# A change to a kernel

A Trainium2 kernel in raw Bass. Each change is traced through the code before it is run; then its result is given, and at the end why.

## The inputs

From the reference program:

~~~python
kernel_name = 'mk_gnn_resnorm_d2_gnn_r8_7e9587'
~~~

The reference program's inputs, by name, type and shape:

~~~text
x: float32 [12500, 96]
src: int32 [212500]
dst: int32 [212500]
edge_attr_96: float32 [212500, 96]
L0_gnn_W: float32 [96, 96]
L0_gnn_b: float32 [96]
L1_gnn_Wq: float32 [96, 96]
L1_gnn_bq: float32 [96]
L1_gnn_Wk: float32 [96, 96]
L1_gnn_bk: float32 [96]
L1_gnn_We: float32 [96, 96]
L1_gnn_be: float32 [96]
L1_gnn_Wv: float32 [96, 96]
L1_gnn_bv: float32 [96]
~~~

## The kernel

This version passes the check below. Parts that the changes do not touch are left out, as marked.

~~~python
from contextlib import ExitStack
import concourse.bass as bass
from concourse import mybir
from concourse.alu_op_type import AluOpType as ALU
FP32 = mybir.dt.float32
I32 = mybir.dt.int32
ACT = mybir.ActivationFunctionType
AX = mybir.AxisListType
DVE_ENGINE = mybir.EngineType.DVE
PE_ENGINE = mybir.EngineType.PE
POOL_ENGINE = mybir.EngineType.Pool
ACT_ENGINE = mybir.EngineType.Activation
SP_ENGINE = mybir.EngineType.SP
P = 128
NODES, EDGES, D, HEADS = 12500, 212500, 96, 8
HD = D // HEADS
NT = -(-NODES // P)
# ... lines 18 to 21 left out
PLAIN = 44
E0 = PLAIN * G * P
RUN = -(-(EDGES - E0) // P)
PADR = RUN * P - (EDGES - E0)
BLK = 11
CAP = BLK * P
# ... lines 28 to 34 stand in the diff
FULL = -(-NT // CT) - 1
NC = FULL + min(2, NT - FULL * CT)
PER = -(-(CN * EDGES) // (NODES * G * P))
# ... lines 38 to 42 left out
W0 = 2 * D
# ... lines 44 to 46 left out
RE = 4
# ... lines 48 to 53 left out
KV = D + W1
# ... lines 55 to 59 left out
def first_tile(c):
    return c * CT if c <= FULL else NT - 1
# ... lines 62 to 67 left out
WIDE = {"turn": 1, "copy": 2, "out": 3, "stats": 4, "root": 4, "norm": 6, "turn_x1": 7, "copy_x1": 7, "project": 8,
        "evict": 8, "turn1": 2, "quot1": 2, "stats1": 3, "norm1": 5, "root1": 5}
NEAR = {"turn": 0, "copy": 0, "out": 1, "stats": 2, "root": 1, "norm": 3, "turn_x1": 3, "copy_x1": 2, "project": 3,
        "evict": 3, "turn1": 1, "quot1": 1, "stats1": 2, "norm1": 3, "root1": 3}
def last0(c):
    if c == NC - 1:
        return NG0 - 1
    edge = (min(CN * (c + 1), (NT - 1) * P) * EDGES) // NODES
    at = edge // (G * P)
    if edge > E0:
# ... lines 78 to 87 stand in the diff
    return last_group(c) + (WIDE if c < FULL - 1 else NEAR)[name]
def build(nc, x, src_pt, dst_pt, first, run_src_in, run_dst_in, run_first_in, ids, edge_t, w0, wqkv, we, out):
    ctx = ExitStack()
    with ctx:
        def sb(name, shape, dt=FP32):
            return ctx.enter_context(nc.sbuf_tensor(name, shape, dt))
        def ps(name, shape, dt=FP32):
            return ctx.enter_context(nc.psum_tensor(name, shape, dt))
        def sem(name):
            return ctx.enter_context(nc.semaphore(name))
# ... lines 98 to 102 left out
        x1 = sb("x1", [P, NT, D])
        sums0 = sb("sums0", [P, SLOTS * W0])
        sums1 = sb("sums1", [W1, SW])
        rows = sb("rows", [P, R1, G, KV])
        src_i = sb("src_i", [P, NG * G], I32)
        rel = sb("rel", [P, NG, G])
        lane = sb("lane", [P, NG0, G])
        src_c = sb("src_c", [P, NC0 * G], I32)
        own = sb("own", [P, CT, W0])
# ... lines 112 to 118 stand in the diff
        worst = sb("worst", [P, 1])
        top2 = sb("top2", [1, 1])
        flag2 = sb("flag2", [1, 1], I32)
        base = sb("base", [P, NG], I32)
        slot = sb("slot", [1, NG], I32)
        halves = sb("halves", [1, NG0, 2], I32)
        done_to = sb("done_to", [P, (NG // PER + 2) * PER], I32)
# ... lines 126 to 130 left out
        late = sb("late", [P, RE * 2 * D + 2 * G * D + 2 * G * W1 + 2 * CT * D])
        score = sb("score", [P, 2, G, HEADS])
        merged = sb("merged", [P, CT, D])
        mt = sb("mt", [D + 1, CN])
        x1t = sb("x1t", [D + 1, CN])
        qkv = sb("qkv", [P, 2, CT, D + KV])
        ys = sb("ys", [P, CT, D])
# ... lines 138 to 145 left out
        ident = sb("ident", [P, P])
        zeros = sb("zeros", [P, 3 * D])
        ones = sb("ones", [1, P])
        w0_sb = sb("w0_sb", [D + 1, D])
        wqkv_sb = sb("wqkv_sb", [D + 1, D + KV])
# ... lines 151 to 161 left out
        prod = late[:, ends[1]:ends[2]].rearrange("p (a b c) -> p a b c", b=G, c=D)
        vals = late[:, ends[2]:ends[3]].rearrange("p (a b c) -> p a b c", b=G, c=W1)
        outs = late[:, ends[3]:ends[4]].rearrange("p (a b c) -> p a b c", b=CT, c=D)
        spread = qkv[:, :, :, :].rearrange("p a b c -> p (a b c)")
        beside = rows[:, :, :, :].rearrange("p a b c -> p (a b c)")[:, R0 * G * D:R0 * G * D + RUN]
        run_dst = late[:, RUN:2 * RUN + 1].bitcast(I32)
        packed = late[:, 0:RUN].bitcast(I32)
# ... lines 169 to 179 stand in the diff
        base_f = spread[0:1, RUN + 64 + NG0:RUN + 64 + NG0 + NC0]
        ahead0 = ahead[0:1, 0:NG0]
        xr = rows[:, :, :, :].rearrange("p a b c -> p (a b c)")[:, 0:R0 * G * D].rearrange(
            "p (a b c) -> p a b c", b=G, c=D)
        dst_i = qkv[:, :, :, :].rearrange("p a b c -> p (a b c)")[:, 0:NG * G].bitcast(I32)
        line = qkv[0:1, :, :, :].rearrange("p a b c -> p (a b c)")
        e_ids = line[:, 0:2 * P].bitcast(I32)
        e_state, e_row, e_diff, e_query, e_proj, e_prod = (
            line[:, lo:hi] for lo, hi in ((3 * D, 6 * D), (6 * D, 6 * D + KV), (9 * D, 11 * D), (11 * D, 12 * D),
# ... lines 189 to 191 left out
        banks = ps("banks", [P, 8, 512])
        ps_sum0 = [banks[:, b, 0:W0] for b in range(2)]
# ... lines 194 to 205 stand in the diff
        ps_q = [banks[:, 2 + b, 0:G * D] for b in range(2)]
        ps_t = banks[:, 4, 0:2 * P]
        ps_sum1 = [banks[0:W1, 5 + b, 0:WIN] for b in range(2)]
        ps_iota = [banks[:, 5 + b, WIN:2 * WIN] for b in range(2)]
        ps_exp = [banks[:, 5 + b, 2 * WIN:2 * WIN + G * HEADS].rearrange("p (a b) -> p a b", b=HEADS)
                  for b in range(2)]
        ps_z = banks[:, 7, 0:CT * W1].rearrange("p (a b) -> p a b", b=W1)
# ... lines 213 to 226 left out
        s_runs = sem("s_runs")
        s_packed = sem("s_packed")
        s_turned = sem("s_turned")
        s_list = sem("s_list")
# ... lines 231 to 245 left out
        s_add = sem("s_add")
# ... lines 247 to 252 left out
        s_mt = sem("s_mt")
        s_yx = sem("s_yx")
# ... lines 255 to 260 left out
        s_norm = sem("s_norm")
        s_xtr = sem("s_xtr")
        s_x1t = sem("s_x1t")
        s_qkv = sem("s_qkv")
        s_ev = sem("s_ev")
        s_kvw = [sem(f"s_kvw{b}") for b in range(2)]
        s_qrw = [sem(f"s_qrw{b}") for b in range(2)]
        s_pad = sem("s_pad")
        s_row1 = [sem(f"s_row1_{r}") for r in range(R1)]
        s_ea = [sem(f"s_ea{r}") for r in range(RE)]
# ... lines 271 to 334 left out
        def ring(c):
            return (first_tile(c) % SLOTS) * P
        def slots(c, n):
            lo = (first_tile(c) % SLOTS) * W0
            return sums0[:, lo:lo + n * W0].rearrange("p (k c) -> p k c", c=W0)
        block = ctx.enter_context(nc.Block())
        @block.sync
        def _(sp):
            def store_tables(c):
                b, n = c % 2, tiles_of_chunk(c)
                sp.wait_ge(s_ev, first_tile(c) + n)
# ... lines 346 to 351 stand in the diff
                b, n = c % 2, tiles_of_chunk(c)
                sp.wait_ge(s_y2, c + 1)
                sp.dma_start(out[:, first_tile(c):first_tile(c) + n, :], outs[:, b, 0:n, :]).then_inc(s_out[b], 16)
            def tables_written():
                for b in range(2):
                    sp.wait_ge(s_kvw[b], 16 * ((NC + 1 - b) // 2))
                    sp.wait_ge(s_qrw[b], 16 * ((NC + 1 - b) // 2))
            sp.dma_start(src_i[:, 0:R0 * G], src_pt[:, 0:R0 * G]).then_inc(s_src[0], 16)
            sp.dma_start(dst_i[:, :], dst_pt).then_inc(s_dst, 16)
            sp.dma_start(base[:, :], first.to_broadcast([P, NG])).then_inc(s_dst, 16)
# ... lines 362 to 365 left out
            sp.dma_start(w0_sb[:, :], w0).then_inc(s_w, 16)
            sp.dma_start(wqkv_sb[:, 0:2 * D], wqkv[:, 0:2 * D]).then_inc(s_w, 16)
# ... lines 368 to 370 left out
            sp.dma_start(run_dst[:, :], run_dst_in).then_inc(s_runs, 16)
            sp.dma_start(packed[:, :], run_src_in).then_inc(s_runs, 16)
            sp.dma_start(run_first[:, :], run_first_in.to_broadcast([P, P])).then_inc(s_runs, 16)
            sp.wait_ge(s_init, 1)
            sp.dma_start(query[NT * P:NT * P + P, :], zeros[:, 0:D]).then_inc(s_pad, 16)
            def edge_by_edge(gathers, s_edge, s_loaded, s_done, s_stored, state, new_state, before_tile=None):
                with sp.Fori(0, NG) as g:
                    for k in range(G):
# ... lines 379 to 384 left out
                        with sp.Fori(0, P) as u:
# ... lines 386 to 389 left out
                            for to, table, which in gathers:
                                sp.dma_start(to, table[bass.ds(rows_of[which], 1), :]).then_inc(s_loaded, 16)
# ... lines 392 to 431 left out
            with sp.If(unequal(sp, SP_ENGINE)):
                flat0 = state0.rearrange("(k p) c -> p k c", p=P)
                flat1 = state1.rearrange("(k p) c -> p k c", p=P)
                sp.dma_start(flat0, zeros[:, :].unsqueeze(1).to_broadcast([P, NT, 3 * D])).then_inc(s_prep, 16)
                sp.dma_start(flat1, zeros[:, 0:W1].unsqueeze(1).to_broadcast([P, NT, W1])).then_inc(s_prep, 16)
# ... lines 437 to 447 left out
                def project(g, k):
# ... lines 449 to 467 left out
            for b in range(2):
                sp.wait_ge(s_out[b], 16 * ((NC + 1 - b) // 2))
        @block.gpsimd
        def _(pool):
            pool.iota(iota_i[:, :], pattern=[[1, P]], base=0, channel_multiplier=0).then_inc(s_const, 1)
            pool.memset(ident[:, :], 1.0).then_inc(s_const, 1)
# ... lines 474 to 504 left out
            with pool.If(1 - unequal(pool, POOL_ENGINE)):
                pool.wait_ge(s_list, 1)
# ... lines 507 to 509 left out
                for b in range(2):
                    pool.wait_ge(s_kvw[b], 16 * ((NC + 1 - b) // 2))
# ... lines 512 to 524 left out
        def _(pe):
            pe.wait_ge(s_const, 4)
            pe.wait_ge(s_both, 2)
            for j in range(2):
                last = nc.tensor.transpose(ps_misc[0:1, j * P:(j + 1) * P], both[:, j:j + 1], ident[:, :])
            last.then_inc(s_flat, 1)
            pe.wait_ge(s_top, 1)
            pe.wait_ge(s_init, 1)
            nc.tensor.matmul(ps_misc[:, 2 * P:2 * P + 1], ones[:, :], top1[:, 2:3], start=True,
# ... lines 534 to 550 stand in the diff
                if c:
                    pe.wait_ge(s_x1t, c)
                for u in range(tiles_of_chunk(c)):
                    last = nc.tensor.transpose(ps_xt[:, u * P:(u + 1) * P], x1[:, first_tile(c) + u, :], ident[:, :])
                last.then_inc(s_xtr, 1)
            def project_nodes(c):
                pe.wait_ge(s_x1t, c + 1)
                for u in range(tiles_of_chunk(c)):
# ... lines 559 to 566 stand in the diff
                    pe.wait_ge(s_fold1, c // RINGC)
                if c:
                    pe.wait_ge(s_quot, c)
                for u in range(tiles_of_chunk(c)):
                    lo = ring(c) + u * P
                    last = nc.tensor.transpose(ps_z[:, u, :], sums1[:, lo:lo + P], ident[0:W1, 0:W1])
# ... lines 573 to 579 left out
                last.then_inc(s_sum, 1)
            with pe.If(1 - irregular(pe, PE_ENGINE)):
# ... lines 582 to 589 stand in the diff
                    nc.tensor.matmul(ps_base, ones[:, :], base_f, start=True, stop=True).then_inc(s_based, 1)
                def turn_worst():
                    pe.wait_ge(s_worst, 1)
# ... lines 593 to 599 stand in the diff
                    if g == 39:
                        turn_worst()
                pe.nop(nofuse=True)
            with pe.If(1 - unequal(pe, PE_ENGINE)):
                def node_stages(at):
                    for c in range(NC):
                        if stage0(c, "turn") == at:
# ... lines 607 to 611 left out
                        if stage0(c, "project") == at:
                            project_nodes(c)
                for g in range(PLAIN, NG0):
                    sum_rows(g)
                    node_stages(g - 1)
                for at in range(NG0 - 1, NG0 + 9):
                    node_stages(at)
# ... lines 619 to 625 stand in the diff
                    for u in range(tiles_of_group(g)):
                        last = nc.tensor.matmul(ps_e[b][:, u * D:(u + 1) * D], ea[:, r, u, :], we_sb[:, :],
# ... lines 628 to 687 left out
        def _(act):
            def copy_merged(c):
                n = tiles_of_chunk(c) * P
# ... lines 691 to 697 stand in the diff
                if c:
                    act.wait_ge(s_norm, c)
                nc.scalar.activation(std[:, 0:n], inv[:, 0:n], ACT.Sqrt).then_inc(s_std, 1)
            def copy_turned(c):
                n = tiles_of_chunk(c) * P
                act.wait_ge(s_xtr, c + 1)
                if c:
                    act.wait_ge(s_qkv, first_tile(c))
                nc.scalar.copy(x1t[0:D, 0:n], ps_xt[:, 0:n]).then_inc(s_x1t, 1)
            def copy_projected(c, n):
                if c >= 2:
                    act.wait_ge(s_kvw[c % 2], 16 * (c // 2))
                    act.wait_ge(s_qrw[c % 2], 16 * (c // 2))
# ... lines 711 to 717 stand in the diff
                nc.scalar.activation(std[:, 0:n], inv[:, 0:n], ACT.Sqrt).then_inc(s_std1, 1)
            act.wait_ge(s_init, 1)
# ... lines 720 to 737 left out
            with act.If(1 - unequal(act, ACT_ENGINE)):
                def own_terms(c):
# ... lines 740 to 742 left out
                    nc.scalar.activation(own[:, 0:n, D:W0], x1[:, first_tile(c):first_tile(c) + n, :],
                                         ACT.Relu).then_inc(s_ownr, 1)
                    act.wait_ge(s_ownr, c + 1)
                    nc.scalar.activation(own[:, 0:n, 0:D], own[:, 0:n, D:W0], ACT.Exp,
# ... lines 747 to 753 stand in the diff
                        if stage0(c, "root") == at:
                            root(c)
                        if stage0(c, "copy_x1") == at:
                            copy_turned(c)
                        if stage0(c, "evict") == at:
                            copy_projected(c, tiles_of_chunk(c) - (c == NC - 1))
# ... lines 760 to 765 left out
                def copy_onehot(g):
                    act.wait_ge(s_tr1, g + 1)
                    nc.scalar.copy(onehot_t[:, g % 2, :, :].rearrange("p a b -> p (a b)"), ps_t).then_inc(s_oht, 1)
# ... lines 769 to 785 left out
            with act.If(unequal(act, ACT_ENGINE)):
# ... lines 787 to 794 left out
                with act.Fori(0, NG * G) as t:
                    act.wait_ge(s_proj, t + 1)
                    nc.scalar.copy(prod[:, 0, 0, :], ps_e[0][:, 0:D]).then_inc(s_pcp, 1)
# ... lines 798 to 804 left out
        def _(dve):
            chain = [0]
            def link(ins):
                chain[0] += 1
                ins.then_inc(s_dve, 1)
                dve.wait_ge(s_dve, chain[0])
# ... lines 811 to 824 left out
            V.memset(every[:, :, D:W0], 0.0).then_inc(s_zero, 1)
# ... lines 826 to 838 left out
            late = shift + last_group(FULL) + 1
# ... lines 840 to 858 left out
            V.tensor_reduce(both[:, 1:2], lim[:, :], AX.X, ALU.max).then_inc(s_both, 1)
            def make_onehot0(g):
                n = G
                V.tensor_tensor(onehot[:, g % RO, 0:n, :], ps_lane[(g + 1) % 2].unsqueeze(1).to_broadcast([P, n, P]),
                                lane[:, g, 0:n].unsqueeze(2).to_broadcast([P, n, P]), ALU.is_equal).then_inc(s_oh, 1)
            def make_onehot1(g):
                n = tiles_of_group(g)
                V.tensor_tensor(onehot1[:, g % RO, 0:n, :], ps_iota[g % 2].unsqueeze(1).to_broadcast([P, n, WIN]),
                                rel[:, g, 0:n].unsqueeze(2).to_broadcast([P, n, WIN]), ALU.is_equal).then_inc(s_oh1, 1)
# ... lines 868 to 871 left out
            V.tensor_reduce(both[:, 0:1], xmax[:, :], AX.X, ALU.max).then_inc(s_both, 1)
            dve.wait_ge(s_flat, 1)
            link(V.tensor_reduce(top1[:, 0:2], ps_misc[0:1, 0:2 * P].rearrange("p (a b) -> p a b", b=P), AX.X, ALU.max))
            V.tensor_scalar(top1[:, 2:3], top1[:, 0:1], 0.0, -1.0, ALU.max, ALU.mult).then_inc(s_top, 1)
# ... lines 876 to 879 left out
            def scale_weights():
                dve.wait_ge(s_w, 64)
                V.tensor_scalar(wqkv_sb[:, 0:D], wqkv_sb[:, 0:D], float(HD) ** -0.5, None, ALU.mult).then_inc(s_wi, 1)
            def messages(c):
# ... lines 884 to 892 stand in the diff
                V.tensor_tensor(held, held, weighted, ALU.mult).then_inc(s_ma, 1)
                dve.wait_ge(s_ma, 2 * c + 2)
                V.tensor_tensor(to, held, x1[:, first_tile(c):first_tile(c) + n, :], ALU.add).then_inc(s_msg, 1)
                if first_tile(c) + SLOTS < NT:
                    V.memset(total, TINY)
                    V.memset(weighted, 0.0).then_inc(s_zero, 1)
            def node_stats(c):
                n = tiles_of_chunk(c)
# ... lines 901 to 907 stand in the diff
                last.then_inc(s_bn, 1)
                dve.wait_ge(s_bn, c + 1)
# ... lines 910 to 913 left out
                V.tensor_scalar(inv[:, 0:n], mv[:, 0:n, 1], EPS_LN, None, ALU.add).then_inc(s_ve, 1)
# ... lines 915 to 922 left out
            def quotients(c):
# ... lines 924 to 929 left out
                V.tensor_scalar(zr[:, 0:n, :], z[:, :, :, HD], EPS_Z, None, ALU.add).then_inc(s_zr, 1)
# ... lines 931 to 933 left out
                V.tensor_tensor(ys[:, 0:n, :].rearrange("p k (h d) -> p k h d", d=HD),
                                z[:, :, :, 0:HD],
                                zr[:, 0:n, :].unsqueeze(3).to_broadcast([P, n, HEADS, HD]), ALU.mult).then_inc(s_quot, 1)
                dve.wait_ge(s_quot, c + 1)
                V.tensor_tensor(ys[:, 0:n, :], ys[:, 0:n, :], x1[:, first_tile(c):first_tile(c) + n, :], ALU.add).then_inc(s_res, 1)
            def out_stats(c):
# ... lines 940 to 949 left out
                V.tensor_scalar(inv[:, 0:n], mv[:, 0:n, 1], EPS_LN, None, ALU.add).then_inc(s_ve1, 1)
# ... lines 951 to 960 left out
            def weigh_rows(g):
                b = g % 2
                dve.wait_ge(s_exp, g + 1)
                V.scalar_tensor_tensor(out=ex[:, b, :, D:2 * D], in0=ps_relu[b][:, :, :], scalar=EPS_MSG,
                                       in1=ex[:, b, :, 0:D], op0=ALU.add, op1=ALU.mult).then_inc(s_p, 1)
# ... lines 966 to 970 left out
            def add_rows(g, low, high):
                dve.wait_ge(s_sum, g + 1)
                if g:
                    dve.wait_ge(s_add, g)
                else:
                    dve.wait_ge(s_zero, 1)
                acc = sums0[0:WIN, bass.ds(low, W0)]
                V.tensor_tensor(acc, acc, ps_sum0[g % 2][0:WIN, :], ALU.add)
                acc = sums0[WIN:P, bass.ds(high, W0)]
# ... lines 980 to 1027 stand in the diff
                        lift_movers()
                    if at == 1:
                        leave_others()
                    if at == 2:
                        set_movers(k)
                    if at == 2 and k + 1 < BITS:
                        find_movers(k + 1)
                    if at == 3:
                        lift_movers()
# ... lines 1037 to 1046 stand in the diff
                            last = V.memset(done0[:, last0(c) + 1:hi], CN * (c + 1) if c < FULL else (NT - 1) * P)
# ... lines 1048 to 1075 stand in the diff
                        V.tensor_reduce(bound[0:1, 7:8], ahead0, AX.X, ALU.min)
                        V.tensor_scalar(halves[:, PLAIN:NG0, 1], base0[:, PLAIN:NG0], 7, SLOTS - 1,
                                        ALU.arith_shift_right, ALU.bitwise_and)
                    if g == 35:
                        link(V.tensor_scalar(halves[:, PLAIN:NG0, 0], base0[:, PLAIN:NG0], WIN, None, ALU.add))
                        link(V.tensor_scalar(halves[:, PLAIN:NG0, 0], halves[:, PLAIN:NG0, 0], 7, SLOTS - 1,
# ... lines 1082 to 1090 left out
                    if g == 38:
# ... lines 1092 to 1102 left out
                        V.tensor_reduce(worst[:, :], bound[:, :], AX.X, ALU.max).then_inc(s_worst, 1)
# ... lines 1104 to 1112 left out
                for g in range(PLAIN):
                    weigh_rows(g)
                    if g:
                        if (g - 1) % 2 == 0:
                            ats = slot_values(g - 1)
# ... lines 1118 to 1126 stand in the diff
                ats = slot_values(PLAIN - 2)
                add_rows(PLAIN - 1, ats[2], ats[3])
            with dve.If(irregular(dve, DVE_ENGINE)):
                V.tensor_copy(flag2[:, :], flag[:, :]).then_inc(s_flag2, 1)
            with dve.If(1 - unequal(dve, DVE_ENGINE)):
                def add_own(c, n_added):
                    n = tiles_of_chunk(c)
                    part = own[:, 0:n, 0:D]
                    dve.wait_ge(s_own, c + 1)
                    if c < RINGC:
                        link(V.tensor_tensor(part, part, unlike[:, c * CT:c * CT + n].unsqueeze(2).to_broadcast(
                            [P, n, D]), ALU.mult))
                    link(V.scalar_tensor_tensor(out=own[:, 0:n, D:W0], in0=own[:, 0:n, D:W0], scalar=EPS_MSG,
                                                in1=part, op0=ALU.add, op1=ALU.mult))
                    dve.wait_ge(s_add, n_added)
                    V.tensor_tensor(slots(c, n), slots(c, n), own[:, 0:n, :], ALU.add).then_inc(s_owned, 1)
                    dve.wait_ge(s_owned, c + 1)
                def copy_projected_end():
                    c, u, k = NC - 1, tiles_of_chunk(NC - 1) - 1, NT - 1
                    if c >= 2:
# ... lines 1147 to 1160 stand in the diff
                            node_norm(c)
                for g in range(PLAIN, NG0 + 1):
                    if g < NG0:
                        weigh_rows(g)
                    if g == PLAIN + 1:
# ... lines 1166 to 1178 left out
                def key_products(g):
# ... lines 1180 to 1182 left out
                    V.tensor_tensor(prod[:, b, 0:n, :], rows[:, r, 0:n, 0:D],
                                    ps_q[b][:, 0:n * D].rearrange("p (a b) -> p a b", b=D), ALU.mult).then_inc(s_pk, 1)
                def weigh_values(g):
                    b, r, n = g % 2, g % R1, tiles_of_group(g)
                    dve.wait_ge(s_exp1, g + 1)
                    V.tensor_tensor(vals[:, b, 0:n, :].rearrange("p a (h e) -> p a h e", e=HV),
                                    rows[:, r, 0:n, D:KV].rearrange("p a (h e) -> p a h e", e=HV),
                                    ps_exp[b][:, 0:n, :].unsqueeze(3).to_broadcast([P, n, HEADS, HV]),
                                    ALU.mult).then_inc(s_vals, 1)
                def edge_scores(g):
                    b, n = g % 2, tiles_of_group(g)
                    dve.wait_ge(s_pk, g + 1)
                    V.tensor_tensor(prod[:, b, 0:n, :], prod[:, b, 0:n, :],
                                    ps_e[b][:, 0:n * D].rearrange("p (a b) -> p a b", b=D), ALU.mult).then_inc(s_pe, 1)
                def add_values(g, at):
# ... lines 1198 to 1203 left out
                    V.tensor_tensor(acc, acc, ps_sum1[g % 2], ALU.add).then_inc(s_add1, 1)
                def head_sums(g):
                    b, n = g % 2, tiles_of_group(g)
                    dve.wait_ge(s_pe, g + 1)
                    V.tensor_reduce(score[:, b, 0:n, :], prod[:, b, 0:n, :].rearrange("p a (h d) -> p a h d", d=HD),
                                    AX.X, ALU.add).then_inc(s_red, 1)
# ... lines 1210 to 1218 left out
                def out_stages(at):
                    for c in range(NC):
# ... lines 1221 to 1225 left out
                            out_stats(c)
                        if stage(c, "norm1") == at:
# ... lines 1228 to 1234 stand in the diff
                make_onehot1(0)
                make_onehot1(1)
# ... lines 1237 to 1254 left out
            with dve.If(unequal(dve, DVE_ENGINE)):
# ... lines 1256 to 1258 left out
                with dve.Fori(0, NG * G * P) as n:
                    dve.wait_ge(s_load, n * 32 + 32)
                    V.tensor_scalar(m, m, 0.0, EPS_MSG, ALU.max, ALU.add).then_inc(s_one, 1)
# ... lines 1262 to 1264 left out
                    V.tensor_tensor(e_diff[:, 0:D], top, e_prod, ALU.subtract).then_inc(s_one, 1)
                    V.tensor_tensor(e_diff[:, D:2 * D], m, e_prod, ALU.subtract).then_inc(s_diff, 1)
# ... lines 1267 to 1271 left out
                    V.tensor_tensor(m, m, e_diff[:, D:2 * D], ALU.mult).then_inc(s_one, 1)
                    dve.wait_ge(s_one, n * 5 + 4)
                    V.tensor_tensor(weight, weight, e_diff[:, D:2 * D], ALU.add).then_inc(s_one, 1)
                    V.tensor_tensor(weighted, weighted, m, ALU.add).then_inc(s_new, 1)
# ... lines 1276 to 1284 left out
                dve.wait_ge(s_norm, NC)
                e_score = e_prod[:, 0:HEADS]
                with dve.Fori(0, NG * G * P) as n:
                    dve.wait_ge(s_load1, n * 64 + 64)
                    V.tensor_tensor(e_query, e_query, e_row[:, 0:D], ALU.mult).then_inc(s_one1, 1)
                    dve.wait_ge(s_one1, n * 4 + 1)
                    V.tensor_tensor(e_query, e_query, e_proj, ALU.mult).then_inc(s_one1, 1)
                    dve.wait_ge(s_one1, n * 4 + 2)
                    V.tensor_reduce(e_score, e_query.rearrange("p (h d) -> p h d", d=HD), AX.X, ALU.add).then_inc(s_one1, 1)
# ... lines 1294 to 1296 left out
                    V.tensor_tensor(e_row[:, D:KV].rearrange("p (h e) -> p h e", e=HV),
                                    e_row[:, D:KV].rearrange("p (h e) -> p h e", e=HV),
                                    e_score.unsqueeze(2).to_broadcast([1, HEADS, HV]), ALU.mult).then_inc(s_one1, 1)
                    dve.wait_ge(s_one1, n * 4 + 4)
                    V.tensor_tensor(e_state[:, 0:W1], e_state[:, 0:W1], e_row[:, D:KV], ALU.add).then_inc(s_new1, 1)
# ... lines 1302 to 1308 left out
def kernel(x, src, dst, edge_attr_96, L0_gnn_W, L0_gnn_b, L1_gnn_Wq, L1_gnn_bq, L1_gnn_Wk, L1_gnn_bk,
# ... lines 1310 to 1313 left out
    x, src, dst, edge, w0, b0, wq, bq, wk, bk, we, be, wv, bv = (
        np.asarray(a) for a in (x, src, dst, edge_attr_96, L0_gnn_W, L0_gnn_b, L1_gnn_Wq, L1_gnn_bq, L1_gnn_Wk,
                                L1_gnn_bk, L1_gnn_We, L1_gnn_be, L1_gnn_Wv, L1_gnn_bv))
# ... lines 1317 to 1319 left out
    run_dst = np.concatenate([dst[E0:], spare.astype(dst.dtype)])
    run_dst = np.stack([run_dst[p * RUN:(p + 1) * RUN + 1] for p in range(P)])
# ... lines 1322 to 1347 left out
~~~

## The check

Each version is built for the chip and then run in the instruction-level simulator with its race detector on. The run must end, and the outputs must be finite and agree with the reference within bounds. A version can fail by a data race, a semaphore race, a deadlock, NaN or inf, wrong values, a read of memory that it has not written, or a refusal by the build. The simulator fills memory that was never written with NaN and refuses most reads of bytes that still belong to an earlier tile. The race detector takes semaphore waits and drains, with what follows from them, as order. Queue order serves between TensorE's matmuls and transposes, except in the row-tile case below; on another engine it does not order a compute instruction's write after an earlier compute instruction's read, whatever the distance. It also counts as data races, when nothing orders them, two engines on one PSUM bank and 32-partition quadrant, reads included; two matmuls from different row tiles of one tiling mode into one bank and quadrant; and two Pool instructions in which different Q7 cores both read or both write the same 16 partitions, the cores being counted from each operand's start partition. A wait on an engine's compute instruction covers its earlier compute instructions. Most reads of SBUF or PSUM bytes last written under another tensor's name are refused, padding included.

## Change 1, to the kernel above

~~~diff
--- before.py
+++ after.py
@@ -28,7 +28,8 @@
 NC0 = P * BLK // G
 NG0 = PLAIN + NC0
 BITS = 7
-LOW = 14
+LOW = 15
+HERE = 2 ** (LOW - 1)
 WIN = 64
 CT = 4
 CN = CT * P
@@ -78,10 +79,10 @@
         run, kept = divmod(edge - E0, RUN)
         at = PLAIN + (run * CAP + kept * (EDGES - NODES) // EDGES) // (G * P)
     return max(at + (LAG if c < FULL - 1 else 0), PLAIN + 2 + 8 * c)
-def at0(c):
-    return last0(c) if c < NC - 1 else max(NG0 - 1, last0(FULL) + 3)
+LAST = {"turn": 0, "copy": -1, "out": 0, "stats": 1, "root": 0, "norm": 3, "turn_x1": 3, "copy_x1": 0, "project": 3,
+        "evict": 3}
 def stage0(c, name):
-    return at0(c) + (WIDE if c < FULL - 1 else NEAR)[name]
+    return last0(c) + (WIDE if c < FULL - 1 else NEAR if c < NC - 1 else LAST)[name]
 def wraps(c):
     return 0 < c <= FULL and c % RINGC == 0
 def stage(c, name):
@@ -112,7 +113,6 @@
         node_i = sb("node_i", [P, SLOTS], I32)
         unlike = sb("unlike", [P, SLOTS])
         run_first = sb("run_first", [P, P], I32)
-        run_first_f = sb("run_first_f", [P, P])
         own_first = sb("own_first", [P, 1])
         base0 = sb("base0", [1, NG0], I32)
         bound = sb("bound", [P, 8])
@@ -169,11 +169,8 @@
         packed_f = late[:, 0:RUN]
         step_to = beside
         bit = beside.bitcast(I32)
-        moved = spread[:, 0:RUN + 2 ** (BITS - 1)].bitcast(I32)
-        stays = late[:, RUN:2 * RUN].bitcast(I32)
-        listed = beside[:, 0:CAP].bitcast(I32)
+        moved = spread[:, 0:RUN + 2 ** (BITS - 1)]
         dst_c = late[:, RUN:RUN + CAP].bitcast(I32)
-        lane_c = spread[:, 0:CAP].bitcast(I32)
         span_c = spread[:, 0:CAP]
         empty = late[:, 0:CAP]
         done0 = spread[0:1, RUN + 64:RUN + 64 + NG0].bitcast(I32)
@@ -194,12 +191,18 @@
         ps_lane = [banks[:, b, W0:W0 + P] for b in range(2)]
         ps_mt = banks[0:D, 2, :]
         ps_relu = [banks[:, 6 + b, 0:G * D].rearrange("p (a b) -> p a b", b=D) for b in range(2)]
-        ps_run = [banks[:, 2 + j, 0:min(4, BLK - 4 * j) * P] for j in range(-(-BLK // 4))]
-        ps_base = banks[:, 5, 0:NC0]
+        wide_f = banks[:, 2:6, :].rearrange("p a b -> p (a b)")
+        wide = wide_f.bitcast(I32)
+        ps_first = banks[:, 5, 0:P]
+        ps_base = banks[:, 5, P:P + NC0]
         ps_worst = banks[0:1, 4, 3 * P:4 * P]
         ps_y = banks[:, 2, 0:CT * D].rearrange("p (a b) -> p a b", b=D)
         ps_merged = banks[:, 3, 0:CT * D].rearrange("p (a b) -> p a b", b=D)
         ps_xt = banks[0:D, 3, :]
+        ps_merged_end = banks[:, 0, W0 + P:W0 + P + D].unsqueeze(1)
+        ps_y_end = banks[:, 0, W0 + P + D:W0 + P + 2 * D].unsqueeze(1)
+        ps_q_end = banks[:, 3, 0:D]
+        ps_mt_end = banks[0:D, 1, W0 + P:W0 + 2 * P]
         ps_qkv = [banks[:, 4 + b, 0:D + KV] for b in range(2)]
         ps_misc = banks[:, 7, :]
         ps_e = [banks[:, b, 0:G * D] for b in range(2)]
@@ -346,6 +349,8 @@
                 lo, hi = first_tile(c) * P, (first_tile(c) + n) * P
                 sp.dma_start(key_value[lo:hi, :].rearrange("(k p) c -> p k c", p=P),
                              qkv[:, b, 0:n, D:D + KV]).then_inc(s_kvw[b], 16)
+                if c == NC - 1:
+                    sp.wait_ge(s_ev, NT + 1)
                 sp.dma_start(query[lo:hi, :].rearrange("(k p) c -> p k c", p=P),
                              qkv[:, b, 0:n, 0:D]).then_inc(s_qrw[b], 16)
             def store_out(c):
@@ -534,17 +539,19 @@
                              stop=True).then_inc(s_spread, 1)
             def turn_merged(c):
                 pe.wait_ge(s_msg, c + 1)
-                if c:
+                if 0 < c < NC - 1:
                     pe.wait_ge(s_yx, c)
+                to = ps_mt if c < NC - 1 else ps_mt_end
                 for u in range(tiles_of_chunk(c)):
-                    last = nc.tensor.transpose(ps_mt[:, u * P:(u + 1) * P], merged[:, u, :], ident[:, :])
+                    last = nc.tensor.transpose(to[:, u * P:(u + 1) * P], merged[:, u, :], ident[:, :])
                 last.then_inc(s_mtr, 1)
             def nodes_out(c):
                 if c == 0:
                     pe.wait_ge(s_wi, 1)
                 pe.wait_ge(s_mt, c + 1)
+                to = ps_y if c < NC - 1 else ps_y_end
                 for u in range(tiles_of_chunk(c)):
-                    last = nc.tensor.matmul(ps_y[:, u, :], mt[:, u * P:(u + 1) * P], w0_sb[:, :], start=True, stop=True)
+                    last = nc.tensor.matmul(to[:, u, :], mt[:, u * P:(u + 1) * P], w0_sb[:, :], start=True, stop=True)
                 last.then_inc(s_y, 1)
             def turn_nodes(c):
                 pe.wait_ge(s_norm, c + 1)
@@ -559,8 +566,13 @@
                     k = first_tile(c) + u
                     if k >= 2:
                         pe.wait_ge(s_ev, k - 1)
-                    nc.tensor.matmul(ps_qkv[k % 2], x1t[:, u * P:(u + 1) * P], wqkv_sb[:, :],
-                                     start=True, stop=True).then_inc(s_qkv, 1)
+                    turned = x1t[:, u * P:(u + 1) * P]
+                    if k < NT - 1:
+                        nc.tensor.matmul(ps_qkv[k % 2], turned, wqkv_sb[:, :], start=True, stop=True).then_inc(s_qkv, 1)
+                    else:
+                        nc.tensor.matmul(ps_qkv[k % 2][:, D:D + KV], turned, wqkv_sb[:, D:D + KV], start=True,
+                                         stop=True).then_inc(s_qkv, 1)
+                        nc.tensor.matmul(ps_q_end, turned, wqkv_sb[:, 0:D], start=True, stop=True).then_inc(s_qkv, 1)
             def turn_sums(c, n_added):
                 pe.wait_ge(s_add1, n_added)
                 if wraps(c):
@@ -582,8 +594,7 @@
                 def turn_runs():
                     pe.wait_ge(s_packed, 1)
                     for i in range(BLK):
-                        last = nc.tensor.transpose(ps_run[i // 4][:, (i % 4) * P:(i % 4 + 1) * P],
-                                                   packed_f[:, i * P:(i + 1) * P], ident[:, :])
+                        last = nc.tensor.transpose(wide_f[:, i * P:(i + 1) * P], packed_f[:, i * P:(i + 1) * P], ident[:, :])
                     last.then_inc(s_turned, 1)
                 def spread_base():
                     pe.wait_ge(s_basef, 1)
@@ -593,7 +604,7 @@
                     nc.tensor.transpose(ps_worst, worst[:, :], ident[:, :]).then_inc(s_worst_t, 1)
                 for g in range(PLAIN):
                     sum_rows(g)
-                    if g == 27:
+                    if g == 28:
                         turn_runs()
                     if g == 34:
                         spread_base()
@@ -619,7 +630,7 @@
                 pe.wait_ge(s_add, NG0)
                 pe.wait_ge(s_norm, NC)
                 pe.wait_ge(s_x1t, NC)
-                pe.wait_ge(s_ev, NT)
+                pe.wait_ge(s_ev, NT + 1)
                 def edge_products(g):
                     b, r = g % 2, g % RE
                     pe.wait_ge(s_ea[r], 16 * (g // RE + 1))
@@ -691,7 +702,7 @@
                 act.wait_ge(s_mtr, c + 1)
                 if c:
                     act.wait_ge(s_y, c)
-                nc.scalar.copy(mt[0:D, 0:n], ps_mt[:, 0:n]).then_inc(s_mt, 1)
+                nc.scalar.copy(mt[0:D, 0:n], (ps_mt if c < NC - 1 else ps_mt_end)[:, 0:n]).then_inc(s_mt, 1)
             def root(c):
                 n = tiles_of_chunk(c)
                 act.wait_ge(s_var, c + 1)
@@ -711,7 +722,12 @@
                 for u in range(n):
                     k = first_tile(c) + u
                     act.wait_ge(s_qkv, k + 1)
-                    nc.scalar.copy(qkv[:, c % 2, u, :], ps_qkv[k % 2]).then_inc(s_ev, 1)
+                    if k < NT - 1:
+                        nc.scalar.copy(qkv[:, c % 2, u, :], ps_qkv[k % 2]).then_inc(s_ev, 1)
+                    else:
+                        nc.scalar.copy(qkv[:, c % 2, u, D:D + KV], ps_qkv[k % 2][:, D:D + KV]).then_inc(s_ev, 1)
+                        act.wait_ge(s_qkv, k + 2)
+                        nc.scalar.copy(qkv[:, c % 2, u, 0:D], ps_q_end).then_inc(s_ev, 1)
             def root1(c):
                 n = tiles_of_chunk(c)
                 act.wait_ge(s_var1, c + 1)
@@ -747,7 +763,7 @@
                                          bias=gneg[:, :]).then_inc(s_own, 1)
                 def node_stages(at):
                     for c in range(NC):
-                        if at0(c) - 4 == at:
+                        if last0(c) - 4 == at:
                             own_terms(c)
                         if stage0(c, "copy") == at:
                             copy_merged(c)
@@ -884,9 +900,10 @@
                 n = tiles_of_chunk(c)
                 total, weighted = slots(c, n)[:, :, 0:D], slots(c, n)[:, :, D:W0]
                 to = merged[:, 0:n, :]
-                held = ps_merged[:, 0:n, :]
+                held = ps_merged[:, 0:n, :] if c < NC - 1 else ps_merged_end
                 if c:
                     dve.wait_ge(s_mtr, c)
+                if 0 < c < NC - 1:
                     dve.wait_ge(s_x1t, c)
                 V.reciprocal(held, total).then_inc(s_ma, 1)
                 dve.wait_ge(s_ma, 2 * c + 1)
@@ -901,7 +918,7 @@
                 dve.wait_ge(s_y, c + 1)
                 if c:
                     dve.wait_ge(s_norm, c)
-                V.tensor_tensor(ys[:, 0:n, :], ps_y[:, 0:n, :], x1[:, first_tile(c):first_tile(c) + n, :], ALU.add).then_inc(s_yx, 1)
+                V.tensor_tensor(ys[:, 0:n, :], (ps_y if c < NC - 1 else ps_y_end)[:, 0:n, :], x1[:, first_tile(c):first_tile(c) + n, :], ALU.add).then_inc(s_yx, 1)
                 dve.wait_ge(s_yx, c + 1)
                 for u in range(n):
                     last = V.bn_stats(bn[:, u, :], ys[:, u, :])
@@ -980,48 +997,50 @@
                 V.tensor_tensor(acc, acc, ps_sum0[g % 2][WIN:P, :], ALU.add).then_inc(s_add, 1)
             with dve.If(1 - irregular(dve, DVE_ENGINE)):
                 def find_ends(g):
+                    if g == 1:
+                        dve.wait_ge(s_runs, 48)
+                        V.tensor_copy(ps_first, run_first[:, :])
+                        link(V.tensor_copy(wide_f[:, 0:RUN + 1], run_dst))
                     if g == 2:
-                        dve.wait_ge(s_runs, 48)
-                        link(V.tensor_tensor(step_to, run_dst[:, 1:RUN + 1], run_dst[:, 0:RUN], ALU.subtract))
+                        link(V.tensor_tensor(step_to, wide_f[:, 1:RUN + 1], run_dst[:, 0:RUN], ALU.subtract))
                     if g == 3:
-                        link(V.tensor_tensor(spread[:, 0:RUN], packed, run_dst[:, 0:RUN], ALU.is_equal))
+                        link(V.tensor_tensor(wide_f[:, 0:RUN], wide_f[:, 0:RUN], packed, ALU.is_equal))
                     if g == 4:
-                        link(V.tensor_tensor(spread[:, 0:RUN], step_to, spread[:, 0:RUN], ALU.is_gt))
+                        link(V.tensor_tensor(spread[:, 0:RUN], step_to, wide_f[:, 0:RUN], ALU.is_gt))
                     if g == 5:
                         V.tensor_reduce(bound[:, 0:1], spread[:, 0:RUN], AX.X, ALU.max)
                     if g == 6:
                         V.tensor_reduce(bound[:, 1:2], step_to, AX.X, ALU.min)
-                        V.tensor_copy(run_first_f[:, :], run_first[:, :])
                         V.tensor_tensor(bound[:, 2:3], run_dst[:, RUN - PADR:RUN - PADR + 1], run_dst[:, 0:1],
                                         ALU.subtract)
                         link(V.tensor_copy(own_first[:, :], run_dst[:, 0:1]))
                     if g == 7:
-                        link(V.tensor_scalar(run_dst[:, 0:RUN], run_dst[:, 0:RUN], own_first[:, :], float(2 ** LOW),
+                        link(V.tensor_scalar(wide_f[:, 0:RUN], run_dst[:, 0:RUN], own_first[:, :], float(2 ** LOW),
                                              ALU.subtract, ALU.mult))
-                        link(V.scalar_tensor_tensor(out=packed, in0=packed, scalar=1.0, in1=run_dst[:, 0:RUN],
-                                                    op0=ALU.add, op1=ALU.add))
                     if g == 8:
-                        V.memset(moved[:, RUN:RUN + 2 ** (BITS - 1)], 0)
-                        link(V.scalar_tensor_tensor(out=packed, in0=step_to, scalar=0.0, in1=packed,
+                        link(V.scalar_tensor_tensor(out=wide_f[:, 0:RUN], in0=packed, scalar=float(HERE),
+                                                    in1=wide_f[:, 0:RUN], op0=ALU.add, op1=ALU.add))
+                    if g == 9:
+                        V.memset(moved[:, RUN:RUN + 2 ** (BITS - 1)], 0.0)
+                        link(V.scalar_tensor_tensor(out=wide[:, 0:RUN], in0=step_to, scalar=0.0, in1=wide_f[:, 0:RUN],
                                                     op0=ALU.is_equal, op1=ALU.mult))
-                        V.tensor_reduce(bound[:, 3:4], packed[:, RUN - PADR:RUN], AX.X, ALU.max)
+                        V.tensor_reduce(bound[:, 3:4], wide[:, RUN - PADR:RUN], AX.X, ALU.max)
                 def find_movers(k):
-                    link(V.tensor_scalar(bit, packed, 2 ** (LOW + k), None, ALU.bitwise_and))
+                    link(V.tensor_scalar(bit, wide[:, 0:RUN], 2 ** (LOW + k), None, ALU.bitwise_and))
                 def lift_movers():
-                    link(V.scalar_tensor_tensor(out=moved[:, 0:RUN], in0=bit, scalar=0.0, in1=packed,
+                    link(V.scalar_tensor_tensor(out=moved[:, 0:RUN], in0=bit, scalar=0.0, in1=wide[:, 0:RUN],
                                                 op0=ALU.is_gt, op1=ALU.mult))
                 def leave_others():
-                    link(V.tensor_tensor(stays, packed, moved[:, 0:RUN], ALU.subtract))
+                    link(V.tensor_tensor(wide[:, 0:RUN], wide[:, 0:RUN], moved[:, 0:RUN], ALU.subtract))
                 def set_movers(k):
-                    to = packed if k < BITS - 1 else packed_f
-                    last = V.tensor_tensor(to, stays, moved[:, 2 ** k:2 ** k + RUN], ALU.add)
-                    if k == BITS - 1:
-                        last.then_inc(s_packed, 1)
+                    if k < BITS - 1:
+                        link(V.tensor_tensor(wide[:, 0:RUN], wide[:, 0:RUN], moved[:, 2 ** k:2 ** k + RUN], ALU.add))
+                    else:
+                        V.tensor_tensor(packed_f, wide[:, 0:RUN], moved[:, 2 ** k:2 ** k + RUN],
+                                        ALU.add).then_inc(s_packed, 1)
                         dve.wait_ge(s_packed, 1)
-                    else:
-                        link(last)
                 def close_up(g):
-                    pair, at = divmod(g - 9, 5)
+                    pair, at = divmod(g - 10, 5)
                     k = 2 * pair
                     if at == 0:
                         find_movers(k)
@@ -1037,10 +1056,10 @@
                     if at == 4:
                         leave_others()
                         set_movers(k + 1)
+                listed = wide[:, 0:CAP].rearrange("q (i p) -> q i p", p=P)
                 def list_edges(g):
-                    if g == 27:
+                    if g == 28:
                         V.tensor_reduce(bound[:, 4:5], packed_f[:, CAP:RUN], AX.X, ALU.max)
-                    if g == 28:
                         V.memset(done0[:, 0:last0(0) + 1], 0)
                         for c in range(NC - 1):
                             hi = last0(c + 1) + 1
@@ -1048,28 +1067,27 @@
                         link(last)
                     if g == 29:
                         dve.wait_ge(s_turned, 1)
-                        for j, part in enumerate(ps_run):
-                            n = min(4, BLK - 4 * j)
-                            last = V.tensor_copy(listed.rearrange("q (p i) -> q i p", i=BLK)[:, 4 * j:4 * j + n, :],
-                                                 part.rearrange("q (i p) -> q i p", p=P))
-                        link(last)
+                        link(V.tensor_copy(wide[:, 0:CAP], wide_f[:, 0:CAP]))
                     if g == 30:
-                        link(V.tensor_scalar(dst_c, listed, LOW, None, ALU.arith_shift_right))
+                        V.tensor_scalar(src_c[:, :].rearrange("q (p i) -> q i p", i=BLK), listed, HERE - 1, None,
+                                        ALU.bitwise_and).then_inc(s_list, 1)
+                    if g == 31:
+                        link(V.tensor_scalar(dst_c.rearrange("q (p i) -> q i p", i=BLK), listed, LOW, None,
+                                             ALU.arith_shift_right))
                         link(V.tensor_tensor(dst_c.rearrange("q (p i) -> q p i", i=BLK),
                                              dst_c.rearrange("q (p i) -> q p i", i=BLK),
-                                             run_first_f[:, :].unsqueeze(2).to_broadcast([P, P, BLK]), ALU.add))
-                    if g == 31:
-                        link(V.tensor_scalar(src_c[:, :], listed, 2 ** LOW - 1, None, ALU.bitwise_and))
-                        V.tensor_scalar(src_c[:, :], src_c[:, :], -1, 0, ALU.add, ALU.max).then_inc(s_list, 1)
+                                             ps_first.unsqueeze(2).to_broadcast([P, P, BLK]), ALU.add))
                     if g == 32:
-                        V.tensor_scalar(lane_c, dst_c, P - 1, None, ALU.bitwise_and)
-                        link(V.tensor_scalar(empty, listed, 0, -1000.0, ALU.is_equal, ALU.mult))
+                        link(V.tensor_scalar(empty.rearrange("q (p i) -> q i p", i=BLK), listed, 0, -1000.0,
+                                             ALU.is_equal, ALU.mult))
+                        link(V.tensor_scalar(wide[:, 0:CAP], dst_c, P - 1, None, ALU.bitwise_and))
                     if g == 33:
                         heads = dst_c[0:1, :].rearrange("q (a b) -> q a b", b=G)[:, :, 0]
                         V.tensor_copy(base_f, heads).then_inc(s_basef, 1)
                         V.tensor_copy(base0[:, PLAIN:NG0], heads)
                         link(V.tensor_copy(base0[:, 0:PLAIN], base[0:1, 0:PLAIN]))
-                        V.tensor_tensor(lane[:, PLAIN:NG0, :].rearrange("p a b -> p (a b)"), lane_c, empty, ALU.add)
+                        V.tensor_tensor(lane[:, PLAIN:NG0, :].rearrange("p a b -> p (a b)"), wide[:, 0:CAP], empty,
+                                        ALU.add)
                     if g == 34:
                         link(V.tensor_tensor(ahead0, base0[:, :], done0, ALU.subtract))
                         V.tensor_reduce(bound[0:1, 6:7], ahead0, AX.X, ALU.max)
@@ -1118,9 +1136,9 @@
                         k = 2 * ((g - 1) % 2)
                         add_rows(g - 1, ats[k], ats[k + 1])
                     make_onehot0(g + 2)
-                    if g < 9:
+                    if g < 10:
                         find_ends(g)
-                    elif g < 27:
+                    elif g < 28:
                         close_up(g)
                     else:
                         list_edges(g)
@@ -1147,14 +1165,17 @@
                         dve.wait_ge(s_kvw[c % 2], 16 * (c // 2))
                         dve.wait_ge(s_qrw[c % 2], 16 * (c // 2))
                     dve.wait_ge(s_qkv, k + 1)
-                    V.tensor_copy(qkv[:, c % 2, u, :], ps_qkv[k % 2]).then_inc(s_ev, 1)
+                    V.tensor_copy(qkv[:, c % 2, u, D:D + KV], ps_qkv[k % 2][:, D:D + KV]).then_inc(s_ev, 1)
+                    dve.wait_ge(s_qkv, k + 2)
+                    V.tensor_copy(qkv[:, c % 2, u, 0:D], ps_q_end).then_inc(s_ev, 1)
                 def node_stages(at):
                     for c in range(NC):
-                        if at0(c) - 1 == at:
-                            add_own(c, min(at + 1, NG0))
-                        if at0(c) == at:
-                            dve.wait_ge(s_add, min(at + 1, NG0))
+                        if last0(c) - 1 == at:
+                            add_own(c, at + 1)
+                        if last0(c) == at:
+                            dve.wait_ge(s_add, at + 1)
                             messages(c)
+                    for c in range(NC):
                         if stage0(c, "stats") == at:
                             node_stats(c)
                         if stage0(c, "norm") == at:
@@ -1228,7 +1249,7 @@
                             out_norm(c)
                 dve.wait_ge(s_sum, NG0)
                 dve.wait_ge(s_norm, NC)
-                dve.wait_ge(s_ev, NT)
+                dve.wait_ge(s_ev, NT + 1)
                 for b in range(2):
                     V.tensor_copy(ps_iota[b], iota_w[:, 0:WIN]).then_inc(s_iota, 1)
                 dve.wait_ge(s_iota, 2)
~~~

### Trace

1. Hunks in order.
- `LOW` 14 to 15, new `HERE`; `at0` removed, `LAST` stage table for chunk NC-1.
- `run_first_f` dropped; `stays`, `listed`, `lane_c` leave SBUF; `moved` becomes fp32.
- `wide_f`/`wide` over PSUM banks 2-5, `ps_first`/`ps_base` in bank 5; `ps_merged_end`, `ps_y_end` in bank 0, `ps_mt_end` in bank 1, `ps_q_end` in bank 3.
- SP: extra `s_ev` wait, NT+1, for the last query store.
- PE: last chunk uses the `_end` areas; last tile projected by two matmuls; `turn_runs` at g 28; later wait `s_ev, NT + 1`.
- ACT: `copy_merged`, `copy_projected`, own terms timed by `last0`.
- DVE: `messages`, `node_stats`, list building, `copy_projected_end`, `node_stages`.

2. Constants. `ps_base` needs P + 1408/G <= 512 and `ps_q` needs G*96 <= 512. G must divide 1408, so G = 4. Then NC0 = 352, NG0 = 396, E0 = 22528, RUN = 1485, PADR = 108, CAP = 1408. NT = 98, FULL = 24, NC = 26. Chunk 24 starts at tile 96 and chunk 25 is tile 97.

3. Does the packed value stay exact in fp32? It is (dst - first)*2^15 + 16384 + src with src < 12500 < 16384. A run of 1485 edges spans about 88 nodes, below 128, so the value stays under 2^22. The AND with 16383 gives src, and an empty place gives 0, which `is_equal 0` finds. The Trainium skill puts exactness at 2^24, so this closes.

4. Does any DVE instruction take two PSUM tensors? `wide_f` with `packed`, `step_to` with `wide_f`, `bit` with `wide`, `wide` with `moved`, `dst_c` with `ps_first`, `wide` with `empty`: each has one. The written dtypes are 4 bytes wide. `wide_f[:, 0:RUN]` reads what g 1 wrote over 0:RUN+1. Closed.

5. PE against DVE in banks 2-5. `turn_runs` writes columns 0-1407, banks 2-4, after `s_packed`, which follows every DVE use of `wide` on its chain. At g 28 DVE reads only `packed_f` and writes `done0`. At g 29 it waits on `s_turned`. `ps_first` is last read at g 31, and `ps_base` is written after `s_basef` at g 33. The printed lines close this.

6. Bank 0 at the end. `messages(25)` runs at 395 after `dve.wait_ge(s_add, at + 1)`, 396, so every `ps_sum0` is consumed. `turn_merged(25)` waits on `s_msg` 26, so writing `ps_mt_end` (bank 1, columns 320-447) and later `ps_y_end` (416-511) meets no DVE access. `ps_q_end` in bank 3 is written after `pe.wait_ge(s_x1t, 26)`, when ACT has read `ps_xt`. `edge_products` is behind `s_norm`, `s_x1t` and `s_ev` 99. Closed.

7. Stage times. `last0(24)`: 12416*17 = 211072; less E0 is 188544 = 126*1485 + 1434. 1434*200000//212500 = 1349. (177408 + 1349)//512 = 349, plus 44 is 393. NEAR applies to 24: copy 393, root 394, copy_x1 395, project 396, evict 396. `last0(25)` is 395: copy 394, turn 395, out 395, root 395, copy_x1 395, stats 396, norm 398, turn_x1 398, project 398, evict 398.

8. Can this order deadlock? ACT at 394: `root(24)` needs `stats(24)` (DVE 395), which needs `nodes_out(24)` (PE 394). Then `copy_merged(25)` needs PE turn(25) at 395, which needs `messages(25)`, ahead of `stats(24)` on DVE. ACT at 395: `copy_turned(24)` needs norm(24), DVE 396; `root(25)` needs stats(25), DVE 396 after norm(24); `copy_turned(25)` needs PE 398 and norm(25). PE gets there through project(24) at 396, where tile 96 waits on `s_x1t` 25, from `copy_turned(24)`, and on `s_ev` 95. Chunk 23 (`last0` 389) evicts at 392, so that is met. `copy_turned(25)` also waits on `s_qkv` 97, which tile 96's matmul gives. ACT's last exps must precede stage 394; lines 760 to 765 are left out. No cycle is visible.

9. Who increments `s_ev` around 97? ACT evicts chunk 24 by `copy_projected(24, 1)`: one increment, tile 96. For chunk 25 its n is 1 - 1 = 0. DVE's `copy_projected_end` gives two increments for tile 97. Is ACT's tile 96 copy ordered before DVE's first one?

10. Before the change `at0(25)` was max(395, 396) = 396, so copy_x1(25) stood at 398 and evict(24) at 396. ACT did tile 96 first, then `copy_turned(25)`, whose `s_x1t` 26 gated `project_nodes(25)`, `s_qkv` 98 and the DVE copy. A wait on an engine's compute instruction covers its earlier compute instructions, so the order was supplied through that wait.

11. After the change copy_x1(25) is at 395 and evict(24) still at 396. ACT issues `copy_turned(25)` and only then tile 96's copy. The path to DVE is now `s_x1t` 26, PE `pe.wait_ge(s_x1t, c + 1)`, `pe.wait_ge(s_ev, k - 1)` with k = 97, so 96. That value is reached by tiles 0-95. The matmul makes `s_qkv` 98 and DVE passes `dve.wait_ge(s_qkv, k + 1)`. Nothing on this path includes tile 96's eviction.

12. Could DVE's other waits restore it? It waits on `s_kvw[1]` and `s_qrw[1]` at 16*12 = 192, the stores of odd chunks 1 to 23. Chunk 24 is even, on index 0. No help. The copies read banks 4 and 5 and write qkv halves 0 and 1, so they do not touch each other directly.

13. Consequence. SP's `store_tables(24)` has `sp.wait_ge(s_ev, first_tile(c) + n)`, 97. From 96, either ACT's tile 96 increment or DVE's first tile 97 increment can satisfy it. With DVE first, the store reads `qkv[:, 0, 0, :]` while ACT may still be writing. Likewise 98 for the key/value store of chunk 25 can be met by ACT's one plus DVE's one in either order, or by DVE's two alone. Only 99 is a total. In likely timing ACT's copy comes first, since PE and DVE latency stand between, so values would probably be right; the missing order remains.

14. Remaining places. `copy_turned(25)` overwrites `x1t` after `s_qkv` 97, so tile 96's matmul has read it. `root(25)` waits on `s_norm` 25 before rewriting `std`. SP reads the last query part after 99, which covers both DVE copies. These close.

15. Weighing. The PSUM list buffer and the end areas hold up. The one fault found is step 11: moving copy, root and copy_x1 of chunk 25 ahead of evict of chunk 24 on ACT drops the order between two engines' increments of `s_ev`, and the wait for 97 becomes ambiguous. It is present on every schedule as a missing order, and the data access behind it is a consequence of the same wait. The forecast is a semaphore race on `s_ev`; the left-out ACT lines leave some doubt.

Verdict before the run: it fails with a semaphore race (chance of passing: 13 in 100).

### Result

The version failed with a semaphore race.

~~~text
SemaphoreRace: DVE (I-42512) increments semaphore 166:s_ev from 97 to 98 and is not ordered after SP (I-159)'s wait for it >= 97, which can be met by Activation (I-30462) (incremented it to 97) and also by this update: on hardware the wait may pass after either.
~~~

## Trying a fix

Step 11 found this. SP I-159 is `store_tables(24)` waiting for 97; Activation I-30462 is tile 96's eviction; DVE I-42512 is the first copy in `copy_projected_end`. That copy needs a wait for tile 96's increment, which also keeps 98 and 99 in order.

~~~diff
--- before.py
+++ after.py
@@ -1166,4 +1166,5 @@
                         dve.wait_ge(s_qrw[c % 2], 16 * (c // 2))
                     dve.wait_ge(s_qkv, k + 1)
+                    dve.wait_ge(s_ev, k)
                     V.tensor_copy(qkv[:, c % 2, u, D:D + KV], ps_qkv[k % 2][:, D:D + KV]).then_inc(s_ev, 1)
                     dve.wait_ge(s_qkv, k + 2)
~~~

With k = 97, DVE's increments to 98 and 99 follow the ACT increment that SP counted. ACT's eviction of tile 96 needs only the first 97 projections and stores of earlier even chunks, none of which waits for DVE's final copy, so no cycle appears. The counts stay 97, 98 and 99. The remaining risk is a later fault in the new PSUM areas or left-out lines that the stopped run hid. Chance of passing: 86 in 100.

The patched version passed the check.

The pass confirms that one wait for 97 ahead of DVE's copies suffices in the simulator; the patched version was not run on a chip. This is a cure: 98 and 99 also come in a fixed order. It gives up the overlap of DVE's first tile 97 copy with ACT's tile 96 eviction. The forecast's "needs only" is too narrow: that eviction also stands behind `copy_turned(25)` in ACT's queue. No cycle follows, because DVE first waits for `s_qkv` 98, and that value already requires `copy_turned(25)`.

## Why change 1 failed

The deciding rule is that an increment that a `>=` wait did not count, but that can also meet it, must be ordered after that wait, or after the increments it counted. Before the change, `at0(25)` = 396 put `copy_turned(25)` at stage 398, behind tile 96's eviction, so the wait on `s_x1t` supplied the second kind of order. After the change `copy_turned(25)` comes first, so DVE's increments follow neither SP's wait for 97 nor ACT's increment for tile 96.

A chip is exposed too: the Trainium skill's architecture page says engines run independently and unsynchronised access to one memory is a real hazard. With DVE first, SP could store `qkv[:, 0, 0, :]` before ACT wrote it. No run showed such values.

The trace in hindsight. The forecast before the first run was right. Steps 9 to 11 decided it: two incrementers of `s_ev`, `copy_x1` of chunk 25 at 395 against `evict` of chunk 24 at 396, and PE's wait of only 96. Recounted, these hold: `last0(24)` = 393, `last0(25)` = 395, old `at0(25)` = 396, and DVE's waits on `s_kvw[1]` and `s_qrw[1]` are for 192.

The message confirms step 13's first ambiguous wait, and the increment it reports agrees with that step's guess that ACT comes first. The ambiguity at 98 was not reported; the added wait removes both. The patched version's pass supports, for the simulator, steps 3 to 6 and step 8's answer on deadlock, which rested partly on left-out ACT lines. It tests the hunks together and proves none of them alone.

To carry over. When a change moves a stage of one engine across another stage that increments a semaphore a second engine also increments, recompute the stage order. Check that the second engine's increment is still ordered after each wait it was not meant to meet, or after the increments that the wait counts. A wait that used to carry that order may now be signalled before the increment.
